# A change to a kernel

A Trainium2 kernel in raw Bass. Each change is traced through the code before it is run; then its result is given, and at the end why.

## The inputs

From the reference program:

~~~python
kernel_name = 'mk_seq_preln_d1_jaxref_r8_712398'
_drawn_inputs = setup_inputs
def setup_inputs(seed: int=0):
    np.random.seed(seed)
    _w = jnp.asarray
    def _L0_attn_setup():
        import jax, jax.numpy as jnp
        import numpy as np
        HIDDEN = 128
        NUM_HEADS = 16
        HEAD = HIDDEN // NUM_HEADS
        LEFT = 64
        RIGHT = 8
        NUM_POS = LEFT + RIGHT + 1
        key = jax.random.key(seed)
        ks = jax.random.split(key, 10)
        s = 1.0 / np.sqrt(HIDDEN)
        return {'hidden_states': jax.random.normal(ks[0], (4, 256, HIDDEN), jnp.float32), 'Wq': jax.random.normal(ks[1], (HIDDEN, HIDDEN), jnp.float32) * s, 'bq': jax.random.normal(ks[2], (HIDDEN,), jnp.float32) * 0.01, 'Wk': jax.random.normal(ks[3], (HIDDEN, HIDDEN), jnp.float32) * s, 'bk': jax.random.normal(ks[4], (HIDDEN,), jnp.float32) * 0.01, 'Wv': jax.random.normal(ks[5], (HIDDEN, HIDDEN), jnp.float32) * s, 'bv': jax.random.normal(ks[6], (HIDDEN,), jnp.float32) * 0.01, 'Wo': jax.random.normal(ks[7], (HIDDEN, HIDDEN), jnp.float32) * s, 'bo': jax.random.normal(ks[8], (HIDDEN,), jnp.float32) * 0.01, 'dist_emb': jax.random.normal(ks[9], (NUM_POS, HEAD), jnp.float32)}
    _L0_attn_in = _L0_attn_setup()
    def _L0_ffn_setup():
        import jax, jax.numpy as jnp
        import numpy as np
        B, S, H, I, E = (2, 512, 128, 64, 8)
        key = jax.random.key(seed)
        ks = jax.random.split(key, 5)
        scale_h = 1.0 / np.sqrt(H)
        scale_i = 1.0 / np.sqrt(I)
        return {'hidden_states': jax.random.normal(ks[0], (B, S, H), dtype=jnp.float32), 'gate_w': jax.random.normal(ks[1], (E, H), dtype=jnp.float32) * scale_h, 'w_gate': jax.random.normal(ks[2], (E, I, H), dtype=jnp.float32) * scale_h, 'w_up': jax.random.normal(ks[3], (E, I, H), dtype=jnp.float32) * scale_h, 'w_down': jax.random.normal(ks[4], (E, H, I), dtype=jnp.float32) * scale_i}
    _L0_ffn_in = _L0_ffn_setup()
    _d = {'L0_attn_hidden_states': _L0_attn_in['hidden_states'], 'L0_attn_Wq': _L0_attn_in['Wq'], 'L0_attn_bq': _L0_attn_in['bq'], 'L0_attn_Wk': _L0_attn_in['Wk'], 'L0_attn_bk': _L0_attn_in['bk'], 'L0_attn_Wv': _L0_attn_in['Wv'], 'L0_attn_bv': _L0_attn_in['bv'], 'L0_attn_Wo': _L0_attn_in['Wo'], 'L0_attn_bo': _L0_attn_in['bo'], 'L0_attn_dist_emb': _L0_attn_in['dist_emb'], 'L0_ffn_gate_w': _L0_ffn_in['gate_w'], 'L0_ffn_w_gate': _L0_ffn_in['w_gate'], 'L0_ffn_w_up': _L0_ffn_in['w_up'], 'L0_ffn_w_down': _L0_ffn_in['w_down']}
    _x0 = _d['L0_attn_hidden_states']
    _d['L0_attn_hidden_states'] = jax.random.normal(jax.random.fold_in(jax.random.key(seed), 1), (16, 256, 128), dtype=_x0.dtype)
    del _x0
    return _d
def setup_inputs(seed=0):
    import zlib
    import numpy as np
    out = dict(_drawn_inputs(seed))
    spreads = {}
    factors = {'L0_attn_bq': 6.457, 'L0_attn_bk': 8.0}
    for name, (base, spread) in spreads.items():
        noise = np.random.default_rng([zlib.crc32(name.encode()), seed]).standard_normal(out[name].shape)
        drawn = base * np.exp(spread * noise) if base else spread * noise
        out[name] = jnp.asarray(drawn.astype(out[name].dtype))
    for name, factor in factors.items():
        out[name] = (out[name] * factor).astype(out[name].dtype)
    return out
~~~

## The kernel

This version passes the check below. Parts that the changes do not touch are left out, as marked.

~~~python
from contextlib import ExitStack
import concourse.bass as bass
from concourse import mybir
ALU = mybir.AluOpType
ACT = mybir.ActivationFunctionType
F32 = mybir.dt.float32
F16 = mybir.dt.float16
AX_X = mybir.AxisListType.X
P = 128
NB = 16
L = 256
D = 128
NH = 16
C = 8
LEFT, RIGHT = 64, 8
NE = 8
NI = 64
NT = L // P
NG = 4
NCH = 16
QR = 32
# ... lines 22 to 25 left out
TZW = XOFF + L
WQ, WK, WV, WO, WG = 0, 128, 256, 384, 512
WGU = WG + NE
WD = WGU + NE * 2 * NI
WALL = WD + (NE // 2) * D
MAX_OF_STEP = [0, 0, 0, 0, 2, 2, 2, 2, 2, 2, 2, 2, 0, 0, 0, 0]
class Batch:
    def __init__(self, trip, off):
        self.trip, self.off = trip, off
        self.par = off % 2
        self.fixed = isinstance(trip, int)
    @property
    def b(self):
        return self.trip * 2 + self.off
    def there(self):
        return not self.fixed or 0 <= self.b < NB
    def by(self, n):
        return Batch(self.trip, self.off + n)
    def count(self, per, k):
        n = self.trip * (2 * per) + (per * self.off + k)
        return None if self.fixed and (n <= 0 or self.b >= NB) else n
    def half(self, per, k):
        return self.trip * per + (per * (self.off // 2) + k) if self.there() else None
def build(nc, x, w_all, biases, b_rows, dist_t, dist0, ident16, ident32, sel, kbias, restrow, iota, turned_q, out):
    with ExitStack() as ctx:
# ... lines 51 to 54 left out
        def sem(name):
            return ctx.enter_context(nc.semaphore(name))
        WF = sb("WF", [P, WALL], F32)
        W16 = sb("W16", [P, 2, WALL], F16)
        BI = sb("BI", [P, 2], F32)
        BR = sb("BR", [P, 2, D], F32)
        TF = sb("TF", [P, TZW], F32)
        TH = sb("TH", [P, TZW], F16)
        TZ = sb("TZ", [P, TZW], F16)
        D0 = sb("D0", [P, 1], F32)
# ... lines 65 to 68 left out
        RESTROW = sb("RESTROW", [P, 1], F32)
# ... lines 70 to 81 left out
        QD = sb("QD", [P, NG, L], F16)
        QP = sb("QP", [P, 4, NG, L // 4], F16)
        K4 = [sb(f"K4{p}", [P, NG, L], F16) for p in range(2)]
        Z = [sb(f"Z{p}", [P, 4, NG, L], F16) for p in range(2)]
        R = [sb(f"R{p}", [P, 4, NH, L // 4], F16) for p in range(2)]
        VS = [sb(f"VS{p}", [P, NT, NH, QR], F32) for p in range(2)]
# ... lines 88 to 112 left out
        REX = sb("REX", [P, NT], F32)
        RP1 = sb("RP1", [P, NT], F32)
        RW = sb("RW", [P, NT], F32)
        MK = sb("MK", [P, NE, L], F16)
        XM = sb("XM", [P, 2, NE, L], F16)
        GUF = sb("GUF", [P, NT, 2, NI], F32)
        GE = sb("GE", [P, NT, NI], F32)
        GP = sb("GP", [P, NT, NI], F32)
        GR = sb("GR", [P, NT, NI], F32)
        GS = sb("GS", [P, NT, NI], F32)
        HF = sb("HF", [P, NT, NI], F32)
        H16 = sb("H16", [P, 2, NT, 2, NI], F16)
        HT = sb("HT", [P, 2, L], F16)
        HM = sb("HM", [P, 2, NE // 2, L], F16)
        Y = [sb(f"Y{p}", [P, NT, D], F32) for p in range(2)]
        MX = [ps("MX0"), ps("MX1")]
        SC = [ps("SC0"), ps("SC1")]
# ... lines 130 to 153 stand in the diff
         s_hm, s_dn_full, s_yf) = [S[n] for n in names]
        def apart(eng, bt):
            if not bt.fixed:
                eng.sem_inc(s_apart, 1)
        def run(eng, step_all):
            for i in range(-2, 4):
                step_all(i // 2, i % 2)
            with eng.Fori(2, 6) as trip:
                for u in range(2):
                    step_all(trip, u)
            for i in range(12, 18):
                step_all(i // 2, i % 2)
        block = ctx.enter_context(nc.Block())
        @block.sync
        def _(sp):
            def load_xf(bt):
                if not bt.there():
                    return
                prev = Batch(bt.trip, bt.off - 2)
                if (due := prev.count(2, 2)) is not None:
                    sp.wait_ge(s_xnf, due)
                apart(sp, bt)
                sp.dma_start(XF[bt.par][:, :, :], x[bass.ds(bt.b, 1), :, :].rearrange(
                    "o (t p) d -> p (o t) d", p=P)).then_inc(s_xf[bt.par], 16)
            def load_xb(bt):
                if not bt.there():
                    return
                if (due := bt.by(-2).count(1, 1)) is not None:
                    sp.wait_ge(s_xbb, due)
# ... lines 183 to 195 stand in the diff
                    if (due := last.count(NCH, NCH)) is not None:
# ... lines 197 to 214 stand in the diff
                    load_xb(cur)
                late = Batch(trip, u - 2)
                if late.there():
                    sp.wait_ge(s_yf, late.count(1, 1))
                    apart(sp, late)
                    sp.dma_start(out[bass.ds(late.b, 1), :, :].rearrange("o (t p) d -> p (o t) d", p=P),
                                 Y[late.par][:, :, :]).then_inc(s_y[late.par], 16)
                nxt2 = Batch(trip, u + 2)
                if nxt2.there():
                    if (due := nxt2.by(-2).half(64, 64)) is not None:
                        sp.wait_ge(s_r[nxt2.par], due)
                        apart(sp, nxt2)
                    sp.wait_ge(s_qp, nxt2.count(2, 2))
                    apart(sp, nxt2)
                    sp.dma_start(turned_q[nxt2.par].rearrange("a p x -> p a x"),
                                 QP[:, :, :, :].rearrange("p a g q -> p a (g q)")).then_inc(s_qpd[nxt2.par], 16)
# ... lines 231 to 237 stand in the diff
                                     M16[32 * j:32 * j + 32, :]).then_inc(s_m[nxt.par], 16)
            run(sp, step_all)
            for par in range(2):
                sp.wait_ge(s_y[par], 16 * NB // 2)
        @block.tensor
        def _(pe):
            mm = nc.tensor.matmul
            def three(out_ap, stat, mov, start, stop):
                mm(out_ap, stat(0), mov(0), start=start, stop=False, skip_group_check=True)
                mm(out_ap, stat(0), mov(1), start=False, stop=False, skip_group_check=True)
                return mm(out_ap, stat(1), mov(0), start=False, stop=stop, skip_group_check=True)
            def chunk(bank, bt, n):
                lb, rt = n // 2, n % 2
                groups = [q for q in range(8 * lb, 8 * lb + 8)
                          if not (rt + 1) * P - 1 <= 4 * q - LEFT]
                for g in range(NG):
                    last = mm(bank[:, P * g:P * g + P], K4[bt.par][:, g, P * rt:P * rt + P],
                              Z[bt.par][:, :, g, QR * lb:QR * lb + QR],
                              start=g == 0, stop=g == NG - 1 and not groups, skip_group_check=True)
                outs = bank[:, :].rearrange("p (g j q a) -> p g j q a", g=NG, j=4, a=4)
                rel = R[bt.par][:, :, :, :].rearrange("p a (j g) q -> p g j a q", j=4)
                for q in groups:
                    at = XOFF + P * rt - 4 * q
                    last = mm(outs[:, :, :, q - 8 * lb, :], TZ[:, at:at + P], rel[:, :, :, :, q],
                              start=False, stop=q == groups[-1], skip_group_check=True)
# ... lines 263 to 269 stand in the diff
                        pe.wait_ge(s_tz, 3)
                if (due := bt.count(NCH, n - 1)) is not None:
                    pe.wait_ge(s_tr, due)
                chunk(MX[n % 2], bt, n).then_inc(s_mx_full, 1)
            def score_chunk(bt, n):
                if n == 0:
                    pe.wait_ge(s_m[bt.par], bt.half(64, 64))
                if (due := bt.count(NCH, n - 1)) is not None:
                    pe.wait_ge(s_exp, due)
                chunk(SC[n % 2], bt, n).then_inc(s_sc_full, 1)
            def select(bank, kind, g0, full):
                for g in (g0, g0 + 1):
                    o = bank[:, L * (g - g0):L * (g - g0) + L]
                    mm(o, SEL[:, 2 * kind, g, :], QK16[:, 0, kind, :], start=True, stop=False)
                    last = mm(o, SEL[:, 2 * kind + 1, g, :], QK16[:, 1, kind, :], start=False, stop=True)
                last.then_inc(full, 1)
            def keys(bt):
                if not bt.there():
                    return
                pe.wait_ge(s_qk16, bt.count(2, 2))
                pe.wait_ge(s_qd, bt.count(2, 2))
                if (due := bt.by(-1).count(2, 1)) is not None:
                    pe.wait_ge(s_m16, due)
                select(BA, 1, 0, s_selk_full)
                if (due := bt.by(-3).count(4, 4)) is not None:
                    pe.wait_ge(s_mk, due)
                select(BC, 1, 2, s_selk_full)
            def pv(bt, half):
# ... lines 298 to 301 left out
                pe.wait_ge(s_exp, bt.count(NCH, NCH // 2 * (half + 1)))
                if (due := bt.count(2, half)) is not None:
                    pe.wait_ge(s_ot, due)
                for g in range(NG):
                    for rt in range(NT):
                        for j in range(4):
                            last = mm(PO[32 * j:32 * j + 32, P * g:P * g + P], VS[bt.par][:, rt, 4 * g + j, :],
# ... lines 309 to 311 left out
            def values(bt):
                if not bt.there():
                    return
                pe.wait_ge(s_k4, bt.count(2, 2))
                for t in range(NT):
                    last = three(BC[:, D * t:D * t + D], lambda s: XT[:, s, P * t:P * t + P],
                                 lambda s: W16[:, s, WV:WV + D], True, True)
# ... lines 319 to 334 left out
            def x_turn(bt):
                if not bt.there():
                    return
                pe.wait_ge(s_xn, bt.count(2, 2))
                if (due := bt.by(-1).count(2, 1)) is not None:
                    pe.wait_ge(s_k4, due)
                if (due := bt.by(-4).count(1, 1)) is not None:
                    pe.wait_ge(s_guf, due)
                turn(BA, lambda s, t: XN[:, s, t, :], s_xt_full)
            def project_out(bt):
                if not bt.there():
                    return
                pe.wait_ge(s_oc16, bt.count(2, 2))
                if (due := bt.by(-1).count(4, 4)) is not None:
                    pe.wait_ge(s_mk, due)
                for t in range(NT):
                    last = three(BB[:, D * t:D * t + D], lambda s: OC16[:, s, P * t:P * t + P],
                                 lambda s: W16[:, s, WO:WO + D], True, True)
                last.then_inc(s_wo_full, 1)
# ... lines 354 to 359 stand in the diff
                                 lambda s: XT[:, s, :], True, True)
                last.then_inc(s_qk_full, 1)
            def down(bt):
                if not bt.there():
                    return
                pe.wait_ge(s_hm, bt.count(2, 2))
                for t in range(NT):
                    for e in range(NE // 2):
                        last = three(BB[:, D * t:D * t + D], lambda s: HM[:, s, e, P * t:P * t + P],
                                     lambda s: W16[:, s, WD + D * e:WD + D * e + D], e == 0, e == NE // 2 - 1)
                last.then_inc(s_dn_full, 1)
            def x2_turn(bt):
                if not bt.there():
                    return
                pe.wait_ge(s_x2n, bt.count(2, 2))
                if (due := bt.by(2).count(1, 1)) is not None:
                    pe.wait_ge(s_v, due)
                turn(BC, lambda s, t: X2N[:, s, t, :], s_x2t_full)
            def queries(bt, half):
                if not bt.there():
                    return
                if half == 0:
                    pe.wait_ge(s_qk16, bt.count(2, 2))
                    select(BA, 0, 0, s_selq_full)
                else:
                    if (due := bt.by(-1).count(1, 1)) is not None:
                        pe.wait_ge(s_v, due)
                    if (due := bt.by(-3).count(1, 1)) is not None:
                        pe.wait_ge(s_x2t, due)
                    select(BC, 0, 2, s_selq_full)
            def logits(bt):
                if not bt.there():
                    return
                pe.wait_ge(s_x2t, bt.count(1, 1))
                if (due := bt.by(-1).count(1, 1)) is not None:
                    pe.wait_ge(s_yf, due)
                for t in range(NT):
                    last = three(BB[:, NE * t:NE * t + NE], lambda s: X2T[:, s, P * t:P * t + P],
                                 lambda s: W16[:, s, WG:WG + NE], True, True)
                last.then_inc(s_lg_full, 1)
# ... lines 400 to 405 stand in the diff
                nc.tensor.transpose(BA[:, 0:P], MXC[:, :], I32[:, :]).then_inc(s_mt_full, 1)
            def masks(bt, n):
                if not bt.there():
                    return
                if n == 0:
                    pe.wait_ge(s_gate, bt.count(7, 5))
                elif n == 1:
                    if (due := bt.by(3).count(2, 2)) is not None:
                        pe.wait_ge(s_qd, due)
                else:
                    if (due := bt.count(4, n - 1)) is not None:
                        pe.wait_ge(s_mk, due)
                bank = (BB, BC)[n % 2]
                for e in (2 * n, 2 * n + 1):
                    for t in range(NT):
                        c = L * (e - 2 * n) + P * t
                        last = mm(bank[:, c:c + P], MSK[:, t, e:e + 1].to_broadcast([P, P]), I16[:, :],
                                  start=True, stop=True)
                last.then_inc(s_mk_full, 1)
# ... lines 425 to 430 stand in the diff
                if (due := bt.by(3).count(2, 1)) is not None:
                    pe.wait_ge(s_k4, due)
                for t in range(NT):
                    for e in range(NE):
                        last = three(BA[:, D * t:D * t + D], lambda s: XM[:, s, e, P * t:P * t + P],
# ... lines 436 to 444 stand in the diff
                for n in range(NCH):
                    if n == 0:
                        keys(i1)
                    if n == 1:
                        pv(m1, 1)
                    if n == 2:
                        values(i1)
                    if n == 3:
                        gate_up(m2)
                    if n == 5:
                        x_turn(i2)
                        project_out(m1)
                    if n == 7:
                        h_turn(m2)
                        project_qk(i2)
                    if n == 10:
# ... lines 461 to 469 left out
                    if n == 14:
                        max_turn(i1)
# ... lines 472 to 478 left out
                    for _ in range(MAX_OF_STEP[n]):
                        if i1.there():
                            max_chunk(i1, nmax)
# ... lines 482 to 484 left out
        def _(act):
            copy = nc.scalar.activation
            def exps(bt, n):
# ... lines 488 to 492 left out
                        act.wait_ge(s_pv_full, due)
                act.wait_ge(s_sc_full, bt.count(NCH, n + 1))
                copy(PT[bt.par][:, rt, :, QR * lb:QR * lb + QR],
                     SC[n % 2][:, :].rearrange("p (h l) -> p h l", h=NH), ACT.Exp,
                     scale=SCALE).then_inc(s_exp, 1)
            def keys(bt):
                if not bt.there():
                    return
                if (due := bt.by(-2).count(NCH, NCH)) is not None:
                    act.wait_ge(s_sc_full, due)
                for half, bank in enumerate((BA, BC)):
                    act.wait_ge(s_selk_full, bt.count(2, half + 1))
                    copy(K4[bt.par][:, 2 * half:2 * half + 2, :],
                         bank[:, :].rearrange("p (g l) -> p g l", g=2), ACT.Identity,
                         bias=KB[:, 0:1]).then_inc(s_k4, 1)
            def queries(bt, half):
# ... lines 509 to 516 stand in the diff
                copy(QP[:, :, 2 * half:2 * half + 2, :],
                     (BA, BC)[half][:, :].rearrange("p (g q a) -> p a g q", g=2, a=4),
                     ACT.Copy).then_inc(s_qp, 1)
                copy(QD[:, 2 * half:2 * half + 2, :],
                     (BA, BC)[half][:, :].rearrange("p (g l) -> p g l", g=2),
                     ACT.Copy).then_inc(s_qd, 1)
            def turned(bt, bank, dst, full, done, user, used):
                if not bt.there():
                    return
                if used is not None:
                    act.wait_ge(user, used)
                act.wait_ge(full, bt.count(1, 1))
                copy(dst[:, :, :], bank[:, 0:2 * P].bitcast(F16).rearrange("p (s l) -> p s l", s=2),
                     ACT.Copy).then_inc(done, 1)
            def qk(bt):
                if not bt.there():
                    return
                if (due := bt.by(-1).count(2, 2)) is not None:
                    act.wait_ge(s_qk16, due)
                act.wait_ge(s_qk_full, bt.count(1, 1))
                for kind in range(2):
                    copy(QKF[:, kind, :], BA[:, L * kind:L * kind + L], ACT.Identity,
                         bias=BI[:, kind:kind + 1]).then_inc(s_qk, 1)
# ... lines 540 to 562 left out
            act.wait_ge(s_cst, 80)
            def step_all(trip, u):
                i2, i1, i0, m1, m2 = [Batch(trip, u + k) for k in (2, 1, 0, -1, -2)]
                for n in range(NCH):
                    if n == 0:
                        keys(i1)
                    if n == 4:
                        gate_exp(m2)
                    if n == 5:
                        turned(i2, BA, XT, s_xt_full, s_xt,
                               s_v_full, i1.count(1, 1))
                    if n == 7:
                        turned(m2, BB, HT, s_ht_full, s_ht,
                               s_hm, m2.by(-1).count(2, 2))
                        qk(i2)
# ... lines 578 to 595 left out
        def _(dve):
            v = nc.vector
            def stats(bt, src, st, mv, done, ready, used):
# ... lines 599 to 602 left out
                for t in range(NT):
                    dve.wait_ge(done, bt.count(4, t + 1))
                    apart(dve, bt)
                    v.bn_aggr(mv[:, t, :], st[:, t, :]).then_inc(done, 1)
            def ln1(bt):
                if not bt.there():
                    return
                before = Batch(bt.trip, bt.off - 1)
                def used():
                    if (due := before.count(2, 2)) is not None:
                        dve.wait_ge(s_xnf, due)
                def ready():
                    if (due := before.count(4, 4)) is not None:
                        dve.wait_ge(s_ln1, due)
                    dve.wait_ge(s_xf[bt.par], bt.half(16, 16))
                stats(bt, XF[bt.par], ST1, MV1, s_ln1, ready, used)
            def normalise(bt, src, mv, rs, full, done):
# ... lines 620 to 633 stand in the diff
                dve.wait_ge(s_rs2, bt.count(2, 2))
                if (due := bt.by(-1).count(2, 2)) is not None:
                    dve.wait_ge(s_x2n, due)
                apart(dve, bt)
                normalise(bt, X2[bt.par], MV2, RS2, X2F, s_x2f)
            def gates_scale(bt):
                if not bt.there():
                    return
                dve.wait_ge(s_gu_full, bt.count(1, 1))
                dve.wait_ge(s_gate, bt.count(7, 7))
                if (due := bt.by(-1).count(1, 1)) is not None:
                    dve.wait_ge(s_ge, due)
                if (due := bt.by(-1).count(4, 4)) is not None:
                    dve.wait_ge(s_h, due)
                v.tensor_tensor(GUF[:, :, :, :].rearrange("p t a i -> p t (a i)"),
                                BA[:, 0:NT * D].rearrange("p (t d) -> p t d", t=NT),
                                RW[:, :].rearrange("p (t o) -> p t o", o=1).to_broadcast([P, NT, D]),
                                ALU.mult).then_inc(s_guf, 1)
            def hidden(bt):
# ... lines 653 to 655 left out
                v.tensor_scalar(GP[:, :, :], GE[:, :, :], 1.0, None, ALU.add).then_inc(s_h, 1)
# ... lines 657 to 659 left out
                v.tensor_tensor(GS[:, :, :], GUF[:, :, 0, :], GR[:, :, :], ALU.mult).then_inc(s_h, 1)
# ... lines 661 to 663 left out
                v.tensor_tensor(HF[:, :, :], GS[:, :, :], GUF[:, :, 1, :], ALU.mult).then_inc(s_h, 1)
# ... lines 665 to 673 left out
            def out_norm(bt):
                if not bt.there():
                    return
                dve.wait_ge(s_ot, bt.count(2, 2))
                v.reciprocal(RD[:, :, :, :], OT[:, :, :, :, C]).then_inc(s_on, 1)
                dve.wait_ge(s_on, bt.count(3, 1))
                for half in range(2):
                    last = v.tensor_tensor(
                        ON[:, 4 * half:4 * half + 4, :, :].rearrange("p b g c -> p g b c"), OT[:, half, :, :, 0:C],
                        RD[:, half, :, :].rearrange("p g (b o) -> p g b o", o=1).to_broadcast([P, NG, 4, C]),
                        ALU.mult)
                last.then_inc(s_on, 1)
                dve.wait_ge(s_on, bt.count(3, 2))
                if (due := bt.by(-1).count(2, 2)) is not None:
                    dve.wait_ge(s_oc16, due)
                v.transpose(OC[:, :], ON[:, :, :, :].rearrange("p b g c -> p (b g c)")).then_inc(s_on, 1)
            def values(bt):
# ... lines 691 to 697 stand in the diff
                v.tensor_tensor(VS[bt.par][:, :, :, 0:C],
                                BC[:, 0:NT * D].rearrange("p (t h c) -> p t h c", t=NT, c=C),
                                BR[:, 0:1, :].rearrange("p o (h c) -> p o h c", c=C)
                                .to_broadcast([P, NT, NH, C]), ALU.add).then_inc(s_v, 1)
            def maxima(bt, n):
                lb, rt = n // 2, n % 2
                if n == 0:
                    if (due := bt.by(-1).count(1, 1)) is not None:
                        dve.wait_ge(s_mxc, due)
                dve.wait_ge(s_mx_full, bt.count(NCH, n + 1))
                v.tensor_reduce(
                    MXR[:, rt, :].rearrange("p (j g b) -> p g j b", j=4, b=8)[:, :, :, lb],
                    MX[n % 2][:, :].rearrange("p (h l) -> p h l", l=QR), axis=AX_X, op=ALU.max,
                    apply_transpose=True).then_inc(s_tr, 1)
            def hidden_mask(bt):
                if not bt.there():
                    return
# ... lines 715 to 718 left out
                for e2 in range(2):
                    q = slice(NI * e2, NI * e2 + NI)
                    mk = MK[q, :, :].rearrange("p (e two) l -> p e two l", two=2)[:, :, e2, :]
                    for s in range(2):
                        last = v.tensor_tensor(HM[q, s, :, :],
                                               HT[q, s:s + 1, :].to_broadcast([NI, NE // 2, L]),
                                               mk, ALU.mult)
                    last.then_inc(s_hm, 1)
            def attended(bt):
# ... lines 728 to 733 left out
                v.tensor_tensor(X2[bt.par][:, :, :], BB[:, 0:NT * D].rearrange("p (t d) -> p t d", t=NT),
                                XBB[:, :, :], ALU.add).then_inc(s_x2, 1)
                before = Batch(bt.trip, bt.off - 1)
# ... lines 737 to 744 left out
            def result(bt):
# ... lines 746 to 748 left out
                prev = Batch(bt.trip, bt.off - 2)
                if (due := prev.half(16, 16)) is not None:
                    dve.wait_ge(s_y[prev.par], due)
                v.tensor_tensor(Y[bt.par][:, :, :], BB[:, 0:NT * D].rearrange("p (t d) -> p t d", t=NT),
                                X2[bt.par][:, :, :], ALU.add).then_inc(s_yf, 1)
            def gate(bt):
                if not bt.there():
                    return
                before = Batch(bt.trip, bt.off - 1)
# ... lines 758 to 767 left out
                v.scalar_tensor_tensor(LIX[:, :, :], LLT[:, :, :], float(NE), IOTA[:, :, :],
                                       ALU.mult, ALU.add).then_inc(s_gate, 1)
# ... lines 770 to 777 left out
            def weight(bt):
                if not bt.there():
                    return
                before = Batch(bt.trip, bt.off - 1)
                dve.wait_ge(s_rex, bt.count(1, 1))
                v.tensor_scalar(RP1[:, :], REX[:, :], 1.0, None, ALU.add).then_inc(s_gate, 1)
# ... lines 784 to 787 left out
            def max_join(bt):
                if not bt.there():
                    return
                dve.wait_ge(s_tr, bt.count(NCH, NCH))
# ... lines 792 to 794 left out
            def max_cut(bt):
# ... lines 796 to 800 left out
                v.tensor_reduce(MN[:, :], BA[:, 0:P].rearrange("p (q l) -> p l q", q=4), axis=AX_X,
                                op=ALU.max).then_inc(s_m16, 1)
                dve.wait_ge(s_m16, bt.count(2, 1))
                if (due := bt.by(-1).half(64, 64)) is not None:
                    dve.wait_ge(s_m[1 - bt.par], due)
                v.tensor_scalar(M16[:, :], MN[:, :], -1.0 / MSCALE, None, ALU.mult).then_inc(s_m16, 1)
            def rows_mask(bt, half):
                if not bt.there():
                    return
                if half == 0:
                    if (due := bt.by(-1).count(1, 1)) is not None:
                        dve.wait_ge(s_gu_full, due)
                dve.wait_ge(s_x2t, bt.count(1, 1))
                dve.wait_ge(s_mk, bt.count(4, 2 * half + 2))
                e = slice(4 * half, 4 * half + 4)
                for s in range(2):
# ... lines 817 to 837 stand in the diff
                for n in range(NCH):
                    if n == 0:
                        rows_mask(m2, 1)
                        ln1(i2)
                    if n == 1:
                        out_turn(m1, 1)
                        out_norm(m1)
                    if n == 2:
                        norm1(i2)
                    if n == 3:
                        values(i1)
                    if n == 4:
                        gates_scale(m2)
                    if n == 5:
                        hidden(m2)
                    if n == 6:
# ... lines 854 to 859 left out
                    if n == 12:
                        max_join(i1)
# ... lines 862 to 865 left out
                    if n == 14:
                        max_cut(i1)
                        rows_mask(m1, 0)
                    for _ in range(MAX_OF_STEP[n]):
                        if i1.there():
                            maxima(i1, nmax)
# ... lines 872 to 874 left out
        def _(pool):
            g = nc.gpsimd
            def cut(bt, hi, lo, src, done, per, k):
                apart(pool, bt)
                g.tensor_scalar(hi, src, 1.0, 0.0, ALU.mult, ALU.add).then_inc(done, 1)
                pool.wait_ge(done, bt.count(per, k + 1))
                g.tensor_tensor(lo, src, hi, ALU.subtract).then_inc(done, 1)
            def rstd1(bt):
                if not bt.there():
                    return
                if (due := bt.by(-1).count(2, 2)) is not None:
                    pool.wait_ge(s_rs1, due)
                pool.wait_ge(s_ln1, bt.count(4, 4))
                apart(pool, bt)
                g.tensor_scalar(VE1[:, :, :], MV1[:, :, 1:2], EPS, None, ALU.add).then_inc(s_rs1, 1)
                pool.wait_ge(s_rs1, bt.count(2, 1))
                g.tensor_tensor(RS1[:, :, :], VE1[:, :, :], HALF[:, :, :], ALU.pow).then_inc(s_rs1, 1)
            def rstd2(bt):
# ... lines 893 to 896 left out
                pool.wait_ge(s_ln2, bt.count(4, 4))
                apart(pool, bt)
                g.tensor_scalar(VE2[:, :, :], MV2[:, :, 1:2], EPS, None, ALU.add).then_inc(s_rs2, 1)
                pool.wait_ge(s_rs2, bt.count(2, 1))
                g.tensor_tensor(RS2[:, :, :], VE2[:, :, :], HALF[:, :, :], ALU.pow).then_inc(s_rs2, 1)
            def rows1(bt):
                if not bt.there():
                    return
                pool.wait_ge(s_xnf, bt.count(2, 2))
                if (due := bt.by(-1).count(1, 1)) is not None:
                    pool.wait_ge(s_xt_full, due)
                cut(bt, XN[:, 0, :, :], XN[:, 1, :, :], XNF[:, :, :], s_xn, 2, 0)
            def rows2(bt):
                if not bt.there():
                    return
                pool.wait_ge(s_x2f, bt.count(2, 2))
# ... lines 913 to 921 stand in the diff
                g.tensor_tensor(XBB[:, :, :], XB[bt.par][:, :, :], BR[:, 1:2, :].to_broadcast([P, NT, D]),
                                ALU.add).then_inc(s_xbb, 1)
            def hidden(bt):
                if not bt.there():
                    return
                pool.wait_ge(s_h, bt.count(4, 4))
                if (due := bt.by(-1).count(1, 1)) is not None:
                    pool.wait_ge(s_ht_full, due)
                src = HF[:, :, :].rearrange("p t (o i) -> p t o i", o=1).to_broadcast([P, NT, 2, NI])
                cut(bt, H16[:, 0, :, :, :], H16[:, 1, :, :, :], src, s_h16, 2, 0)
            def attention(bt):
                if not bt.there():
                    return
                pool.wait_ge(s_on, bt.count(3, 3))
                if (due := bt.by(-1).count(1, 1)) is not None:
                    pool.wait_ge(s_wo_full, due)
                cut(bt, OC16[:, 0, :], OC16[:, 1, :], OC[:, :], s_oc16, 2, 0)
            def qk(bt):
                if not bt.there():
                    return
                pool.wait_ge(s_qk, bt.count(2, 2))
                if (due := bt.by(-1).count(2, 2)) is not None:
                    pool.wait_ge(s_selk_full, due)
                if (due := bt.by(-1).count(2, 2)) is not None:
                    pool.wait_ge(s_selq_full, due)
# ... lines 947 to 955 stand in the diff
                residual(m1)
                hidden(m2)
                rstd2(m1)
                rows2(m1)
                qk(i2)
            run(pool, step_all)
def kernel(L0_attn_hidden_states, L0_attn_Wq, L0_attn_bq, L0_attn_Wk, L0_attn_bk, L0_attn_Wv, L0_attn_bv,
           L0_attn_Wo, L0_attn_bo, L0_attn_dist_emb, L0_ffn_gate_w, L0_ffn_w_gate, L0_ffn_w_up, L0_ffn_w_down):
    import numpy as np
    import concourse.bacc as bacc
    from concourse.bass_utils import run_bass_kernel_spmd
    a = {k: np.asarray(v) for k, v in dict(
        x=L0_attn_hidden_states, wq=L0_attn_Wq, bq=L0_attn_bq, wk=L0_attn_Wk, bk=L0_attn_bk, wv=L0_attn_Wv,
        bv=L0_attn_bv, wo=L0_attn_Wo, bo=L0_attn_bo, dist=L0_attn_dist_emb, gw=L0_ffn_gate_w,
        wg=L0_ffn_w_gate, wu=L0_ffn_w_up, wd=L0_ffn_w_down).items()}
    wo_rows = a["wo"].T.reshape(NG, 4, C, D).transpose(1, 0, 2, 3).reshape(D, D)
    gu = np.stack([a["wg"], a["wu"]], 1).transpose(3, 0, 1, 2).reshape(D, NE * 2 * NI)
    wd = a["wd"].reshape(NE // 2, 2, D, NI).transpose(1, 3, 0, 2).reshape(2 * NI, (NE // 2) * D)
    w_all = np.concatenate([a["wq"].T, a["wk"].T, a["wv"].T, wo_rows, a["gw"].T, gu, wd], axis=1)
    biases = np.stack([a["bq"], a["bk"]], 1)
    b_rows = np.broadcast_to(np.stack([a["bv"], a["bo"]])[None], (P, 2, D))
    at = np.clip(np.arange(TZW)[None, :] - XOFF - np.arange(4)[:, None], -LEFT, RIGHT) + LEFT
# ... lines 978 to 993 left out
    arrays = {
        "x": a["x"], "w_all": w_all, "biases": biases, "b_rows": b_rows,
# ... lines 996 to 1009 left out
~~~

## The check

Each version is built for the chip and then run in the instruction-level simulator with its race detector on. The run must end, and the outputs must be finite and agree with the reference within bounds. A version can fail by a data race, a semaphore race, a deadlock, NaN or inf, wrong values, a read of memory that it has not written, or a refusal by the build. The simulator fills memory that was never written with NaN and refuses most reads of bytes that still belong to an earlier tile.

## Change 1, to the kernel above

~~~diff
--- before.py
+++ after.py
@@ -130,24 +130,25 @@
         PO = ps("PO")
         BA, BB, BC = ps("BA"), ps("BB"), ps("BC")
         s_cst = sem("s_cst")
+        s_wqkvo = sem("s_wqkvo")
         s_wld = sem("s_wld")
         s_zero = sem("s_zero")
+        s_ones = sem("s_ones")
         s_w16 = sem("s_w16")
         s_tz = sem("s_tz")
         s_half = sem("s_half")
         s_apart = sem("s_apart")
         s_xf = [sem(f"s_xf{p}") for p in range(2)]
         s_xb = [sem(f"s_xb{p}") for p in range(2)]
-        s_z = [sem(f"s_z{p}") for p in range(2)]
         s_r = [sem(f"s_r{p}") for p in range(2)]
         s_qpd = [sem(f"s_qpd{p}") for p in range(2)]
         s_m = [sem(f"s_m{p}") for p in range(2)]
         s_y = [sem(f"s_y{p}") for p in range(2)]
-        names = ("ln1 rs1 xnf xn xt_full xt qk_full qk qk16 selk_full k4 selq_full qd qp v_full v mx_full tr mxc "
+        names = ("z ln1 rs1 xnf xn xt_full xt qk_full qk qk16 selk_full k4 selq_full qd qp v_full v mx_full tr mxc "
                  "mt_full m16 sc_full exp pv_full ot on oc16 xbb wo_full x2 ln2 rs2 x2f x2n x2t_full x2t lg_full "
                  "gate rex mk_full mk xm gu_full guf ge h h16 ht_full ht hm dn_full yf").split()
         S = {n: sem("s_" + n) for n in names}
-        (s_ln1, s_rs1, s_xnf, s_xn, s_xt_full, s_xt, s_qk_full, s_qk, s_qk16, s_selk_full, s_k4, s_selq_full, s_qd,
+        (s_z, s_ln1, s_rs1, s_xnf, s_xn, s_xt_full, s_xt, s_qk_full, s_qk, s_qk16, s_selk_full, s_k4, s_selq_full, s_qd,
          s_qp, s_v_full, s_v, s_mx_full, s_tr, s_mxc, s_mt_full, s_m16, s_sc_full, s_exp, s_pv_full,
          s_ot, s_on, s_oc16, s_xbb, s_wo_full, s_x2, s_ln2, s_rs2, s_x2f, s_x2n, s_x2t_full, s_x2t, s_lg_full,
          s_gate, s_rex, s_mk_full, s_mk, s_xm, s_gu_full, s_guf, s_ge, s_h, s_h16, s_ht_full, s_ht,
@@ -183,13 +184,14 @@
                 apart(sp, bt)
                 sp.dma_start(XB[bt.par][:, :, :], x[bass.ds(bt.b, 1), :, :].rearrange(
                     "o (t p) d -> p (o t) d", p=P)).then_inc(s_xb[bt.par], 16)
+            load_xf(Batch(0, 0))
+            sp.dma_start(WF[:, 0:WGU], w_all[:, 0:WGU]).then_inc(s_wqkvo, 16)
             for dst, src in ((I16, ident16), (SEL, sel), (KB, kbias), (BI, biases), (BR, b_rows)):
                 sp.dma_start(dst[:], src).then_inc(s_cst, 16)
-            sp.dma_start(WF[:, :], w_all).then_inc(s_wld, 16)
+            load_xf(Batch(0, 1))
             for dst, src in ((TF, dist_t), (D0, dist0), (RESTROW, restrow), (I32, ident32), (IOTA, iota)):
                 sp.dma_start(dst[:], src).then_inc(s_wld, 16)
-            load_xf(Batch(0, 0))
-            load_xf(Batch(0, 1))
+            sp.dma_start(WF[:, WGU:WALL], w_all[:, WGU:WALL]).then_inc(s_wld, 16)
             def step_all(trip, u):
                 nxt, last, cur, nxt3 = Batch(trip, u + 1), Batch(trip, u - 1), Batch(trip, u), Batch(trip, u + 3)
                 if nxt.there():
@@ -197,18 +199,13 @@
                         sp.wait_ge(s_sc_full, due)
                         apart(sp, nxt)
                     if nxt.fixed and nxt.b < 2:
-                        sp.wait_ge(s_zero, 4)
+                        sp.wait_ge(s_zero, 2 * nxt.b + 2)
                     sp.wait_ge(s_qpd[nxt.par], nxt.half(16, 16))
                     apart(sp, nxt)
                     for a in range(4):
                         sp.dma_start(R[nxt.par][32 * a:32 * a + 32, a, :, :].rearrange(
                             "p (j g) q -> p j (g q)", j=4),
                             turned_q[nxt.par, a].rearrange("(j p) x -> p j x", j=4)).then_inc(s_r[nxt.par], 16)
-                    sp.wait_ge(s_qd, nxt.count(2, 2))
-                    apart(sp, nxt)
-                    for j in range(4):
-                        q = slice(32 * j, 32 * j + 32)
-                        sp.dma_start(Z[nxt.par][q, j, :, :], QD[q, :, :]).then_inc(s_z[nxt.par], 16)
                 if nxt3.there() and not (nxt3.fixed and nxt3.b < 2):
                     load_xf(nxt3)
                 if cur.there():
@@ -231,7 +228,7 @@
                 if nxt.there():
                     sp.wait_ge(s_m16, nxt.count(2, 2))
                     apart(sp, nxt)
-                    sp.wait_ge(s_z[nxt.par], nxt.half(64, 64))
+                    sp.wait_ge(s_z, nxt.count(4, 4))
                     for j in range(4):
                         row = 32 * j + 3 * C
                         sp.dma_start(Z[nxt.par][row:row + 1, j, :, :].rearrange("o g (b l) -> o (g b) l", l=QR),
@@ -263,7 +260,7 @@
                 return last
             def max_chunk(bt, n):
                 if n == 0:
-                    pe.wait_ge(s_z[bt.par], bt.half(64, 64))
+                    pe.wait_ge(s_z, bt.count(4, 4))
                     pe.wait_ge(s_r[bt.par], bt.half(64, 64))
                     pe.wait_ge(s_k4, bt.count(2, 2))
                     if bt.fixed and bt.b == 0:
@@ -354,6 +351,8 @@
             def project_qk(bt):
                 if not bt.there():
                     return
+                if bt.fixed and bt.b == 0:
+                    pe.wait_ge(s_w16, 2)
                 pe.wait_ge(s_xt, bt.count(1, 1))
                 for kind, w in enumerate((WQ, WK)):
                     last = three(BA[:, L * kind:L * kind + L], lambda s: W16[:, s, w:w + D],
@@ -400,6 +399,8 @@
             def max_turn(bt):
                 if not bt.there():
                     return
+                if bt.fixed and bt.b == 0:
+                    pe.wait_ge(s_wld, 96)
                 pe.wait_ge(s_mxc, bt.count(1, 1))
                 if (due := bt.by(1).count(2, 1)) is not None:
                     pe.wait_ge(s_qd, due)
@@ -425,6 +426,8 @@
             def gate_up(bt):
                 if not bt.there():
                     return
+                if bt.fixed and bt.b == 0:
+                    pe.wait_ge(s_w16, 4)
                 pe.wait_ge(s_xm, bt.count(2, 2))
                 if (due := bt.by(2).count(2, 1)) is not None:
                     pe.wait_ge(s_m16, due)
@@ -436,9 +439,7 @@
                                      lambda s: W16[:, s, WGU + 2 * NI * e:WGU + 2 * NI * (e + 1)],
                                      e == 0, e == NE - 1)
                 last.then_inc(s_gu_full, 1)
-            pe.wait_ge(s_w16, 2)
             pe.wait_ge(s_cst, 80)
-            pe.wait_ge(s_wld, 96)
             def step_all(trip, u):
                 i2, i1, i0, m1, m2 = [Batch(trip, u + k) for k in (2, 1, 0, -1, -2)]
                 nmax = 0
@@ -509,8 +510,8 @@
                 if not bt.there():
                     return
                 if half == 0:
-                    if (due := bt.by(-1).half(64, 64)) is not None:
-                        act.wait_ge(s_z[1 - bt.par], due)
+                    if (due := bt.by(-1).count(4, 4)) is not None:
+                        act.wait_ge(s_z, due)
                     if (due := bt.by(-1).half(16, 16)) is not None:
                         act.wait_ge(s_qpd[1 - bt.par], due)
                 act.wait_ge(s_selq_full, bt.count(2, half + 1))
@@ -620,14 +621,38 @@
                 for t in range(NT):
                     v.tensor_scalar(full[:, t, :], src[:, t, :], mv[:, t, 0:1], rs[:, t, :],
                                     ALU.subtract, ALU.mult).then_inc(done, 1)
+            def cut_projections():
+                dve.wait_ge(s_wqkvo, 16)
+                v.tensor_copy(W16[:, 0, 0:WGU], WF[:, 0:WGU]).then_inc(s_w16, 1)
+                dve.wait_ge(s_w16, 1)
+                v.tensor_tensor(W16[:, 1, 0:WGU], WF[:, 0:WGU], W16[:, 0, 0:WGU], ALU.subtract).then_inc(s_w16, 1)
+            def other_constants():
+                v.memset(R[0][:], 0.0).then_inc(s_zero, 1)
+                dve.wait_ge(s_wld, 96)
+                v.tensor_scalar(TF[:, :], TF[:, :], D0[:, 0:1], None, ALU.subtract).then_inc(s_tz, 1)
+                dve.wait_ge(s_tz, 1)
+                v.tensor_copy(TH[:, :], TF[:, :]).then_inc(s_tz, 1)
+                dve.wait_ge(s_tz, 2)
+                v.scalar_tensor_tensor(TZ[:, :], TH[:, :], RESTROW[:, 0:1], TF[:, :],
+                                       ALU.mult, ALU.add).then_inc(s_tz, 1)
+                v.memset(Z[1][:], 0.0).then_inc(s_zero, 1)
+                v.memset(R[1][:], 0.0).then_inc(s_zero, 1)
+                v.tensor_copy(W16[:, 0, WGU:WALL], WF[:, WGU:WALL]).then_inc(s_w16, 1)
+                dve.wait_ge(s_w16, 3)
+                v.tensor_tensor(W16[:, 1, WGU:WALL], WF[:, WGU:WALL], W16[:, 0, WGU:WALL],
+                                ALU.subtract).then_inc(s_w16, 1)
             def norm1(bt):
                 if not bt.there():
                     return
+                if bt.fixed and bt.b == 0:
+                    cut_projections()
                 dve.wait_ge(s_rs1, bt.count(2, 2))
                 if (due := bt.by(-1).count(2, 2)) is not None:
                     dve.wait_ge(s_xn, due)
                 apart(dve, bt)
                 normalise(bt, XF[bt.par], MV1, RS1, XNF, s_xnf)
+                if bt.fixed and bt.b == 0:
+                    other_constants()
             def norm2(bt):
                 if not bt.there():
                     return
@@ -691,7 +716,8 @@
                 if not bt.there():
                     return
                 if bt.fixed and bt.b < 2:
-                    dve.wait_ge(s_zero, 6)
+                    dve.wait_ge(s_ones, 2)
+                    dve.wait_ge(s_cst, 80)
                 dve.wait_ge(s_v_full, bt.count(1, 1))
                 if (due := bt.by(-2).count(2, 2)) is not None:
                     dve.wait_ge(s_pv_full, due)
@@ -817,21 +843,7 @@
                     last = v.tensor_tensor(XM[:, s, e, :], X2T[:, s:s + 1, :].to_broadcast([P, 4, L]),
                                            MK[:, e, :], ALU.mult)
                 last.then_inc(s_xm, 1)
-            for p in range(2):
-                v.memset(Z[p][:], 0.0).then_inc(s_zero, 1)
-                v.memset(R[p][:], 0.0).then_inc(s_zero, 1)
-            for p in range(2):
-                v.memset(VS[p][:], 1.0).then_inc(s_zero, 1)
-            dve.wait_ge(s_wld, 96)
-            v.tensor_copy(W16[:, 0, :], WF[:, :]).then_inc(s_w16, 1)
-            dve.wait_ge(s_w16, 1)
-            v.tensor_tensor(W16[:, 1, :], WF[:, :], W16[:, 0, :], ALU.subtract).then_inc(s_w16, 1)
-            v.tensor_scalar(TF[:, :], TF[:, :], D0[:, 0:1], None, ALU.subtract).then_inc(s_tz, 1)
-            dve.wait_ge(s_tz, 1)
-            v.tensor_copy(TH[:, :], TF[:, :]).then_inc(s_tz, 1)
-            dve.wait_ge(s_tz, 2)
-            v.scalar_tensor_tensor(TZ[:, :], TH[:, :], RESTROW[:, 0:1], TF[:, :],
-                                   ALU.mult, ALU.add).then_inc(s_tz, 1)
+            v.memset(Z[0][:], 0.0).then_inc(s_zero, 1)
             def step_all(trip, u):
                 i2, i1, i0, m1, m2 = [Batch(trip, u + k) for k in (2, 1, 0, -1, -2)]
                 nmax = 0
@@ -913,9 +925,28 @@
                 if (due := bt.by(-1).count(1, 1)) is not None:
                     pool.wait_ge(s_x2t_full, due)
                 cut(bt, X2N[:, 0, :, :], X2N[:, 1, :, :], X2F[:, :, :], s_x2n, 2, 0)
+            def stack_queries(bt):
+                if not bt.there():
+                    return
+                if bt.fixed and bt.b < 2:
+                    pool.wait_ge(s_zero, 2 * bt.b + 1)
+                if (due := bt.by(-2).count(NCH, NCH)) is not None:
+                    pool.wait_ge(s_sc_full, due)
+                pool.wait_ge(s_qd, bt.count(2, 2))
+                if (due := bt.by(-3).count(2, 2)) is not None:
+                    pool.wait_ge(s_x2n, due)
+                apart(pool, bt)
+                for j in range(4):
+                    q = slice(32 * j, 32 * j + 32)
+                    g.tensor_scalar(Z[bt.par][q, j, :, :], QD[q, :, :], 1.0, 0.0,
+                                    ALU.mult, ALU.add).then_inc(s_z, 1)
+                    pool.wait_ge(s_z, bt.count(4, j + 1))
+                    apart(pool, bt)
             def residual(bt):
                 if not bt.there():
                     return
+                if bt.fixed and bt.b == 0:
+                    pool.wait_ge(s_cst, 80)
                 if (due := bt.by(-1).count(1, 1)) is not None:
                     pool.wait_ge(s_x2, due)
                 pool.wait_ge(s_xb[bt.par], bt.half(16, 16))
@@ -947,9 +978,11 @@
                 cut(bt, QK16[:, 0, :, :], QK16[:, 1, :, :], QKF[:, :, :], s_qk16, 2, 0)
             g.memset(HALF[:, :, :], -0.5).then_inc(s_half, 1)
             pool.wait_ge(s_half, 1)
-            pool.wait_ge(s_cst, 80)
+            for p in range(2):
+                g.memset(VS[p][:], 1.0).then_inc(s_ones, 1)
             def step_all(trip, u):
                 i2, i1, i0, m1, m2 = [Batch(trip, u + k) for k in (2, 1, 0, -1, -2)]
+                stack_queries(i1)
                 rstd1(i2)
                 attention(m1)
                 rows1(i2)
~~~

### Trace

1. Diff in order.
 - New semaphores `s_wqkvo`, `s_ones`. The pair `s_z[0..1]` becomes one `s_z`, first in both `names` and the unpacking tuple.
 - SP prelude: X of batch 0 first, WF columns 0:WGU on `s_wqkvo`, five constants on `s_cst`, X of batch 1, five constants and WF columns WGU:WALL on `s_wld`.
 - SP step: the `s_zero` wait becomes `2*b+2`. The four QD to Z DMAs and their `s_qd` wait go. The M16 DMA waits on the new `s_z`.
 - PE: `max_chunk` waits `s_z` at count(4,4). The prelude waits on `s_w16` and `s_wld` go; waits appear in `project_qk`, `max_turn` and `gate_up` for batch 0.
 - ACT `queries`: WAR wait on the new `s_z`.
 - DVE: prelude keeps only the Z[0] memset. `cut_projections` and `other_constants` run inside `norm1` for batch 0. `values` waits `s_ones` and `s_cst`.
 - Pool: `stack_queries(i1)` starts each step, `residual` gains the `s_cst` wait, and the VS memsets move here.

2. Prelude DMA totals. `s_cst` gets I16, SEL, KB, BI, BR: 5 x 16 = 80. `s_wld` gets TF, D0, RESTROW, I32, IOTA and the WF tail: 6 x 16 = 96. `s_wqkvo` gets 16. The Trainium skill says an intermediate DMA count tells nothing about which bytes landed; every wait here is on a full total. WF columns 0:520 and 520:WALL are disjoint, so the first cut may overlap the tail load.
 `load_xf(Batch(0,0))` has prev count(2,2) = 2*(-2)+2 = -2, hence None; for off 1 it is 0, also None. Neither blocks SP.

3. `s_zero`, incremented by DVE alone: Z0 gives 1, R0 gives 2, Z1 gives 3, R1 gives 4. Pool waits 2*b+1, so 1 for Z0 and 3 for Z1. SP waits 2*b+2, so 2 for R0 and 4 for R1. All four match the buffer written next; the skill states VectorE's queue is strict FIFO.

4. Weights. `s_w16` reaches 1 and 2 for columns 0:520 (WQ, WK, WV, WO, and WG at 512:520), then 3 and 4 for the rest. Does some matmul read W16 too early? `project_qk` of batch 0 waits 2, and `values`, `project_out` and `logits` follow it on PE. `gate_up` of batch 0 waits 4; `down` needs HM derived from that same batch's gate_up and reads the WD columns later. The low half waits for its high half: `dve.wait_ge(s_w16, 1)` and then 3. Every reader is covered.

5. Constants whose early wait went. I32 is read in `max_turn`, with a new wait at 96. TZ is guarded by the printed `pe.wait_ge(s_tz, 3)`. IOTA is read by DVE in `gate`, long after `other_constants` waited 96. Pool's BR is read in `residual`, where batch 0 waits 80. DVE's BR is read in `values`, which waits 80. ACT keeps `act.wait_ge(s_cst, 80)`. The body of `turn` is left out; its printed banks are bitcast to F16, consistent with I16.

6. Do the VS ones reach PE and DVE in order? Pool memsets both, `s_ones` to 2; DVE `values` waits 2 for batches 0 and 1 before writing columns 0:C and raising `s_v`. PE waits `s_v` in `queries` half 1 and `x2_turn` before the corresponding `pv`. The order Pool, DVE, PE is carried by semaphores.

7. Does `stack_queries(i1)` at the head of Pool's step deadlock? It needs `s_qd` of i1, while PE's `x_turn(i2)` at n=5 needs Pool's `rows1(i2)` later in that same Pool step. If PE issued queries(i1) after n=5 there would be a cycle. The call lines are left out, but `keys(i1)` at n=0 already waits `pe.wait_ge(s_qd, bt.count(2, 2))`, so queries of i1 were issued in the previous step. `max_turn(i1)` waiting on `bt.by(1)` of `s_qd` agrees: queries(i2) stand before n=14. There is no cycle here.
 Two of its other waits: `s_sc_full` for by(-2) = m1, scored as i0 in the previous step; `s_x2n` for by(-3) = m2, produced by Pool one step earlier. Both lie behind.

8. Values by hand. Step -1 (trip -1, u 1): i1 is batch 0, trip -1 off 2, so count(4,4) = -8+8+4 = 4; by(-2) gives 0, hence None. Pool waits `s_zero` 1 and `s_qd` 2, then writes four blocks, `s_z` 1..4. In the loop at trip 3, u 0, i1 is batch 7 with count 24+4+4 = 32; by(-2) is batch 5, needing 96 of `s_sc_full`. Batch 15 ends at 64, and in the next step i1.there() is false. One engine increments `s_z` and waits after each block, so no other producer can satisfy a count.

9. Z accesses. The stack writes diagonal blocks `Z[q, j]`; off-diagonals keep the memset zeros. Reuse two batches later waits for all 16 score chunks, which are also after the M16 row DMA, since `score_chunk` waited `s_m` at 64. PE's first max read waits `s_z`. SP's M16 row write waits `s_m16`, which comes after all max chunks, and `s_z`. The race candidates on Z close.

10. QD: Pool reads after `s_qd`; ACT overwrites in `queries(i2)` only after `s_z` of i1. That Pool work is at the head of the step and depends only on the prior step. R's DMA keeps its `s_sc_full` and `s_qpd` waits, and the removed `s_qd` wait guarded only QD.

11. Operand legality: GpSimd reads and writes fp16 SBUF [32, 4, 256] at partitions 0, 32, 64, 96, same partitions on both sides, so no cross-core read; no PSUM. x*1.0+0.0 in fp32 returns the fp16 value. Step count of semaphores grows by one. No buffer grows.

12. Startup order in step -2: DVE does ln1, the weight cut, then waits `s_rs1`; Pool's `rstd1` needs only `s_ln1`. Apart from DVE's own increments, the long `other_constants` waits only on SP's unconditional loads. SP then waits `s_qp` of batch 0, reachable through PE's `s_w16` 2. No ring forms.

13. Forecast: a pass. The riskiest new access is Pool's write of Z two batches on; `pool.wait_ge(s_sc_full, due)` with the `s_zero` wait closes it. Residual doubt lies in unprinted lines that might name a constant or `s_z`.

Verdict before the run: it passes the check (chance of passing: 87 in 100).

### Result

The version passed the check.

## Why change 1 passed

A near version failed with a data race:

~~~text
RaceCondition: Serialization hazard (Pool instruction with Q7 core 0 reading SBUF partitions 32-47 then Pool instruction with Q7 core 2 reading SBUF partitions 32-47): the earlier instruction is Pool instruction #16 and engine Pool is only synchronized with Pool instructions through #14 when the current instruction issues; two Q7 cores both reading, or both writing, the same 16 SBUF partitions at the same time can corrupt data and hang the Pool engine (seen on trn2 hardware). Make the Pool engine wait for the earlier instruction's completion before it issues the current one.
Earlier instruction:
[cut]
~~~

From that version to this one:

~~~diff
--- before.py
+++ after.py
@@ -934,4 +934,6 @@
                     pool.wait_ge(s_sc_full, due)
                 pool.wait_ge(s_qd, bt.count(2, 2))
+                if (due := bt.by(-3).count(2, 2)) is not None:
+                    pool.wait_ge(s_x2n, due)
                 apart(pool, bt)
                 for j in range(4):
@@ -939,4 +941,6 @@
                     g.tensor_scalar(Z[bt.par][q, j, :, :], QD[q, :, :], 1.0, 0.0,
                                     ALU.mult, ALU.add).then_inc(s_z, 1)
+                    pool.wait_ge(s_z, bt.count(4, j + 1))
+                    apart(pool, bt)
             def residual(bt):
                 if not bt.there():
~~~

The easiest place to break is the Pool queue itself. `stack_queries` adds four `g.tensor_scalar` instructions on `QD[q, :, :]`, with q starting at partitions 0, 32, 64 and 96, beside Pool work that covers all 128 partitions. Q7 cores count from an operand's start partition, so core 0 serves partitions 32-47 of the second block, while core 2 serves them in a full instruction.

The Trainium skill's GPSIMD page says consecutive Pool instructions are no barrier between cores. The message adds that two cores reading, or both writing, the same 16 partitions can collide.

The near version lacked both differing waits. Its message has core 0 on 32-47 first, then core 2: likely the second block followed by a full instruction later in the step; the cut message does not name the pair. Here `pool.wait_ge(s_z, bt.count(4, j + 1))` waits for each block to finish before Pool goes on.

The opposite order, full instruction then block, is what the added `pool.wait_ge(s_x2n, due)` guards. For i1, `by(-3)` is m2, whose `rows2` ran in the previous step. The later `qk` of i1 is covered through `s_qd`, because `select` reads QK16 after `s_qk16`. As `qk` stands after `rows2` in Pool's queue, that older wait appears to cover `rows2` too, so the `s_x2n` wait is not shown to be needed. Neither wait was run alone.

On a chip. No chip run of this version is shown, and a pass in the simulator leaves that open.

The trace in hindsight. The forecast was right, but no step closed the real risk. Step 11 came nearest and is false: "same partitions on both sides, so no cross-core read". A block at start 32 puts core 0 on 32-47, where a 128-partition neighbour uses core 2. Step 8 is false on "by(-2) gives 0": `Batch(-1, 0).count(NCH, NCH)` is -32 + 0 + 16 = -16, still None. Step 13 names the `s_sc_full` wait as closing the riskiest access; the Pool hazard was elsewhere. Step 8 did cite the wait after each block, only for counting; step 7 cited the `s_x2n` wait, only against deadlock. Steps 5 and 7 rested partly on left-out lines. The pass settles, in the simulator, step 13's doubt over unprinted lines.

To carry over. When a change adds Pool instructions on part of the partitions with a nonzero start beside full-width ones, map Q7 cores from each operand's start and check that a completion wait separates overlapping neighbours in both orders.
